# A change to a kernel

A Trainium2 kernel in raw Bass. Each change is traced through the code before it is run; then its result is given, and at the end why.

## The inputs

From the reference program:

~~~python
kernel_name = 'mk_hybrid_d1_jaxref_r8_c911b9'
~~~

The reference program's inputs, by name, type and shape:

~~~text
L0_attn_a_x: float32 [4, 512, 256]
L0_attn_a_norm_w: float32 [256]
L0_attn_a_in_proj_w: float32 [512, 256]
L0_attn_a_conv_w: float32 [4, 256, 256]
L0_attn_a_conv_b: float32 [256]
L0_attn_a_x_proj_w: float32 [96, 256]
L0_attn_a_dt_proj_w: float32 [256, 64]
L0_attn_a_dt_proj_b: float32 [256]
L0_attn_a_A_log: float32 [256, 16]
L0_attn_a_D: float32 [256]
L0_attn_a_out_proj_w: float32 [256, 256]
L0_attn_b_W_in: float32 [256, 1312]
L0_attn_b_A_log: float32 [64]
L0_attn_b_dt_bias: float32 [64]
L0_attn_b_B_norm_bias: float32 [1, 64]
L0_attn_b_C_norm_bias: float32 [1, 64]
L0_attn_b_W_out: float32 [512, 256]
L0_ffn_router_w: float32 [256, 8]
L0_ffn_router_b: float32 [8]
L0_ffn_expert_w: float32 [8, 256, 256]
L0_ffn_expert_b: float32 [8, 256]
L0_ffn_proj_w: float32 [256, 256]
L0_ffn_proj_b: float32 [256]
L0_ffn_norm_w: float32 [256]
~~~

## The kernel

This version passes the check below. Parts that the changes do not touch are left out, as marked.

~~~python
from contextlib import ExitStack
import concourse.bass as bass
import numpy as np
# ... lines 4 to 9 stand in the diff
P = 128
NB = 4
T = 512
D = 256
KD = D // P
TB = T // P
NT = NB * TB
LN_EPS = 1e-5
class Chain:
    def __init__(self, eng, sem, per):
        self.eng, self.sem, self.per, self.base, self.k = eng, sem, per, 0, 0
# ... lines 21 to 27 left out
        assert self.k == self.per, (self.k, self.per)
def bc_last(ap, n):
# ... lines 30 to 36 stand in the diff
    Z = (6, 10)
    with ExitStack() as ctx:
        def sb(name, shape, dt=F32):
            return ctx.enter_context(nc.sbuf_tensor("m_" + name, shape, dt))
        def ps(name, shape):
            return ctx.enter_context(nc.psum_tensor("m_" + name, shape, F32))
        def sem(name):
            return ctx.enter_context(nc.semaphore("m_" + name))
# ... lines 45 to 49 left out
        norm_w = sb("norm_w", [P, KD])
# ... lines 51 to 63 left out
        half = sb("half", [P, TB])
# ... lines 65 to 74 left out
        sp_l = sb("sp_l", [P, KD, T])
        sz = sb("sz", [P, 2, KD, T])
        xs = sb("xs", [P, 2, KD, T])
        delta = sb("delta", [P, 2, KD, T])
        u = sb("u", [P, 2, KD, T])
        bc3 = sb("bc3", [3 * 2 * NS, 2, T], BF16)
# ... lines 81 to 89 stand in the diff
        Bps = ps("Bps", [P, 2, T])
        Cps = ps("Cps", [P, 2, T])
# ... lines 92 to 100 left out
        s_bs = sem("bias_step")
# ... lines 102 to 135 left out
        s_g = sem("g_ready")
# ... lines 137 to 141 left out
        def is_first(b):
            return isinstance(b, int) and b == 0
# ... lines 144 to 146 left out
        def _(sp):
            xv = x_dram.rearrange("b (t p) d -> b p t d", p=P)
            sp.dma_start(x_res[:, 0:TB, :], xv[0]).then_inc(s_x0, 16)
# ... lines 150 to 152 left out
            def rows(dst, src, sem):
                sp.dma_start(dst[:], src.rearrange("(k p) n -> p k n", p=P)).then_inc(sem, 16)
            column(norm_w, w["norm_w"], s_wn)
            rows(w_in, w["in_proj_w"], s_wi)
            sp.dma_start(w_conv[:], w["conv_w"].rearrange("j (k p) n -> p j k n", p=P)).then_inc(s_wc, 16)
            column(conv_b, w["conv_b"], s_wc)
            rows(w_xp, w["x_proj_w"], s_wx)
            sp.dma_start(w_dt[:], w["dt_proj_w"]).then_inc(s_wd, 16)
# ... lines 161 to 171 stand in the diff
            nc.gpsimd.memset(half[:], -0.5).then_inc(s_half, 1)
            nc.gpsimd.memset(eps[:], LN_EPS).then_inc(s_half, 1)
            pool.wait_ge(s_half, 2)
            chain.link(nc.gpsimd.memset(ident[:], 0.0))
            nc.gpsimd.affine_select(out=ident[:], in_=ident[:], compare_op=ALU.not_equal, fill=1.0, base=0,
# ... lines 177 to 179 left out
            def scales(b):
                pool_chain.begin(b)
                pool.wait_ge(s_var, b + 1)
                if not is_first(b):
                    pool.wait_ge(s_h, b)
                pool_chain.link(nc.gpsimd.tensor_tensor(ms[:], var[:], eps[:], ALU.add))
                pool_chain.link(nc.gpsimd.tensor_tensor(rstd[:], ms[:], half[:], ALU.pow))
                pool_chain.link(nc.gpsimd.tensor_tensor(ms[:], var[:], rstd[:], ALU.mult))
                pool_chain.link(nc.gpsimd.tensor_tensor(ms[:], ms[:], rstd[:], ALU.mult))
                pool_chain.link(nc.gpsimd.tensor_tensor(ms[:], ms[:], eps[:], ALU.add))
                pool_chain.link(nc.gpsimd.tensor_tensor(r2[:], ms[:], half[:], ALU.pow))
                nc.gpsimd.tensor_tensor(r2[:], r2[:], rstd[:], ALU.mult).then_inc(s_r2, 1)
                pool_chain.end()
            def residual(b, rows):
                pool.wait_ge(s_xn, b + 1)
                pool.wait_ge(s_h, b + 1)
# ... lines 196 to 201 stand in the diff
                ins = nc.gpsimd.affine_select(out=sel[:], in_=sel[:], compare_op=ALU.not_equal, fill=1.0,
                                              base=-2 * NS * part, pattern=[[-1, 2 * NS], [0, P]],
                                              channel_multiplier=1)
                if part < 2:
# ... lines 206 to 211 stand in the diff
        @block.tensor
        def _(pe):
# ... lines 214 to 266 left out
            pieces = {3: transposes,
# ... lines 268 to 294 left out
            def out_proj(b, fronts):
                pe.wait_ge(s_g, b + 1)
# ... lines 297 to 305 left out
            def sequence(b, ahead):
                for n in range(NS):
# ... lines 308 to 323 left out
                    if ahead and n in pieces:
                        pieces[n](b + 1)
                if not ahead:
                    accumulate(b, NS - 1)
# ... lines 328 to 335 stand in the diff
            broadcast_C(0, 0)
# ... lines 337 to 342 left out
        def _(act):
            def take_hT(b):
                if is_first(b):
                    act.wait_ge(s_wn, 16)
                for k in range(KD):
                    act.wait_ge(s_full, full(b, HT + k))
                    nc.scalar.activation(hT[:, k, :], front[(HT + k) % 2][:], ACT.Copy,
                                         scale=norm_w[:, k:k + 1]).then_inc(s_hT, 1)
            def take_xc(b, k):
                act.wait_ge(s_full, full(b, XC + k))
                nc.scalar.activation(xc[:, k, CT - 1:], front[(XC + k) % 2][:], ACT.Copy).then_inc(s_xc, 1)
            def take_z(b, k):
                act.wait_ge(s_full, full(b, Z[k]))
                nc.scalar.activation(sz[:, b % 2, k, :], front[Z[k] % 2][:], ACT.Silu).then_inc(s_sz, 1)
            def take_conv(b, k):
# ... lines 358 to 360 left out
                nc.scalar.activation(xs[:, b % 2, k, :], front[(CV + k) % 2][:], ACT.Silu,
                                     bias=conv_b[:, k:k + 1]).then_inc(s_xs, 1)
            def take_dlow(b):
                act.wait_ge(s_full, full(b, DBC))
                nc.scalar.activation(dlow[:], front[DBC % 2][0:R, :], ACT.Copy).then_inc(s_dlow, 1)
            def softplus(b):
# ... lines 367 to 369 left out
                nc.scalar.activation(sp_l[:], sp_e[:], ACT.Ln, bias=1.0).then_inc(s_spl, 1)
            pieces = {5: take_hT, 6: lambda b: take_xc(b, 0), 7: lambda b: take_xc(b, 1),
                      9: lambda b: take_conv(b, 0), 11: lambda b: (take_conv(b, 1), take_z(b, 0)),
                      13: take_dlow, 15: softplus}
            def sequence(b, ahead):
                for n in range(NS):
# ... lines 376 to 380 left out
                    for m in range(KD):
                        ins = nc.scalar.activation(dA[:, step % 3, m, :], delta[:, b % 2, m, :], ACT.Exp,
                                                   scale=a_neg[:, m, n:n + 1])
                    ins.then_inc(s_dA, 1)
                    if n == 1:
# ... lines 386 to 393 stand in the diff
            sequence(0, True)
# ... lines 395 to 398 left out
        def _(dve):
# ... lines 400 to 427 left out
            def split_bc(b):
# ... lines 429 to 434 left out
                nc.vector.tensor_tensor(bc3[2 * n:3 * n, b % 2, :], rest[n:2 * n, :], bc3[n:2 * n, b % 2, :],
                                        ALU.subtract).then_inc(s_bc3, 1)
# ... lines 437 to 452 left out
            pieces = {0: statistics, 2: normalise, 12: split_bc, 13: softplus_in}
# ... lines 454 to 460 left out
            def gate(b):
                dve.wait_ge(s_hcu, NS * (b + 1))
                for m in range(KD):
                    ins = nc.vector.scalar_tensor_tensor(y2[:, m, :], xs[:, b % 2, m, :], d_skip[:, m:m + 1],
                                                         yps[:, m, :], ALU.mult, ALU.add)
# ... lines 466 to 472 stand in the diff
                    dve.wait_ge(s_o, KD * b + j + 1)
                    rows = x_res[:, bass.ds(TB * b + 2 * j, 2), :]
                    nc.vector.tensor_tensor(rows, rows, front[1 - j][:].rearrange("p (t d) -> p t d", t=2),
                                            ALU.add).then_inc(s_xo, 1)
            def sequence(b, ahead):
                for n in range(NS):
# ... lines 479 to 500 left out
                    if ahead and n in pieces:
                        pieces[n](b + 1)
                if not ahead:
                    gate(b)
# ... lines 505 to 514 stand in the diff
            dve.wait_ge(s_wa, 32)
            sequence(0, True)
# ... lines 517 to 519 left out
class FfnBiases:
    def __init__(self, nc, ctx, w):
        E = w["router_w"].shape[1]
        self.w, self.E = w, E
        self.PB, self.RB = E * D, E * D + D
        self.n = E * D + D + E
        self.parts = ctx.enter_context(nc.sbuf_tensor("bias_parts", [96, self.n], BF16))
        self.loaded = ctx.enter_context(nc.semaphore("biases_loaded"))
        self.ready = ctx.enter_context(nc.semaphore("bias_parts_cleared"))
        self.whole = None
    def load(self, sp):
        w, PB, RB = self.w, self.PB, self.RB
        sp.dma_start(self.whole[0:1, 0:PB], w["expert_b"].rearrange("e d -> (e d)").unsqueeze(0)).then_inc(self.loaded, 16)
        sp.dma_start(self.whole[0:1, PB:RB], w["proj_b"].unsqueeze(0)).then_inc(self.loaded, 16)
        sp.dma_start(self.whole[0:1, RB:], w["router_b"].unsqueeze(0)).then_inc(self.loaded, 16)
def split_bias(nc, dve, bias, step):
    whole, parts = bias.whole, bias.parts
    dve.wait_ge(bias.loaded, 48)
    dve.wait_ge(bias.ready, 1)
    nc.vector.tensor_copy(parts[0:1], whole[0:1]).then_inc(step, 1)
    dve.wait_ge(step, 1)
    nc.vector.tensor_tensor(whole[32:33], whole[0:1], parts[0:1], ALU.subtract).then_inc(step, 1)
    dve.wait_ge(step, 2)
    nc.vector.tensor_copy(parts[32:33], whole[32:33]).then_inc(step, 1)
    dve.wait_ge(step, 3)
    nc.vector.tensor_tensor(parts[64:65], whole[32:33], parts[32:33], ALU.subtract)
class FfnSignals:
    EB = 2
    def __init__(self, nc, ctx, w):
        E = w["router_w"].shape[1]
        self.experts = [ctx.enter_context(nc.semaphore(f"experts_{j}_loaded")) for j in range(E // self.EB)]
# ... lines 551 to 590 stand in the diff
        eps = sb("eps", [P, TB])
        rms_eps = sb("rms_eps", [P, 1])
# ... lines 593 to 595 left out
        mv = sb("mv", [P, TB, 2])
        ve = sb("ve", [P, TB])
# ... lines 598 to 603 stand in the diff
        rank = sb("rank", [P, 2, E])
        picked = sb("picked", [P, E])
        mid = sb("mid", [P, 2])
        th = sb("th", [P, 2, E])
        wt = sb("wt", [P, E])
        gate = sb("gate", [P, 2, E])
# ... lines 610 to 614 left out
        ss = sb("ss", [P, 2])
# ... lines 616 to 618 left out
        hps = ps("hps", [P, NBANK, EB * D])
        zps = ps("zps", [P, KD, P])
        rps = ps("rps", [P, 2, E])
        cps = ps("cps", [P, KD, P])
        ops = ps("ops", [P, D])
        s_const = sem("constants_ready")
        s_var = sem("var_ready")
        s_rstd = sem("rstd_ready")
        s_pool = sem("pool_step")
# ... lines 628 to 633 stand in the diff
        s_th = sem("tanh_ready")
        s_gate = sem("gate_ready")
        s_h = sem("experts_full")
        s_s = sem("silu_ready")
# ... lines 638 to 647 left out
        def is_first(t):
            return isinstance(t, int) and t == 0
        @block.sync
        def _(sp):
            if load_now:
                weights.load(sp)
        @block.gpsimd
        def _(pool):
            nc.gpsimd.memset(half[:], -0.5).then_inc(s_const, 1)
            nc.gpsimd.memset(eps[:], LN_EPS).then_inc(s_const, 1)
# ... lines 658 to 665 stand in the diff
            def scales(g):
                pool.wait_ge(s_var, g + 1)
                chain.link(nc.gpsimd.tensor_tensor(ve[:], mv[:, :, 1], eps[:], ALU.add))
                nc.gpsimd.tensor_tensor(rstd[:], ve[:], half[:], ALU.pow).then_inc(s_rstd, 1)
            def rms(tile, q):
# ... lines 671 to 673 left out
                nc.gpsimd.tensor_tensor(rr[:, q:q + 1], ms[:, q:q + 1], half[:, 0:1], ALU.pow).then_inc(s_rr, 1)
# ... lines 675 to 690 left out
        def _(pe):
            def turn_z(tile, q):
                pe.wait_ge(s_z, tile + 1)
                if not is_first(tile):
                    pe.wait_ge(s_zT, tile)
# ... lines 696 to 698 left out
            def router(tile, q):
                pe.wait_ge(s_zT, tile + 1)
                if is_first(tile):
                    pe.wait_ge(signals.router, LOADED)
                for k in range(KD):
                    nc.tensor.matmul(rps[:, q, :], zT[:, q, k, :], w_r[:, k, :], start=(k == 0), stop=False)
                nc.tensor.matmul(rps[:, q, :], ones[:], bias3[:, RB:], start=False, stop=True).then_inc(s_r, 1)
            def experts(tile, q, j):
# ... lines 707 to 718 stand in the diff
                for k in range(KD):
                    mm = nc.tensor.transpose(cps[:, k, :], acc[:, q, k * P:(k + 1) * P], ident[:])
                mm.then_inc(s_ct, 1)
            def project(tile, q):
# ... lines 723 to 725 left out
                else:
                    pe.wait_ge(signals.proj, LOADED)
                for k in range(KD):
                    nc.tensor.matmul(ops[:], cT[:, q, k, :], w_p[:, k, :], start=(k == 0), stop=False)
                nc.tensor.matmul(ops[:], ones[:], bias3[:, PB:RB], start=False, stop=True).then_inc(s_o, 1)
            def group(g, last):
                for t in range(TB):
# ... lines 733 to 735 left out
                    for j in range(NBANK):
                        experts(tile, q, j)
                        if j == 1 and not (last and t == TB - 1):
# ... lines 739 to 741 left out
                        if j == 3 and started:
                            project(tile - 1, (t - 1) % 2)
# ... lines 744 to 750 stand in the diff
                group(g, False)
            group(NB - 1, True)
        @block.scalar
# ... lines 754 to 759 stand in the diff
                nc.scalar.activation(th[:, q, :], lg[:, q, :], ACT.Tanh, bias=mid[:, q:q + 1],
                                     scale=-2.0).then_inc(s_th, 1)
            def silu(tile, q, j):
                act.wait_ge(s_h, NBANK * tile + j + 1)
# ... lines 764 to 775 stand in the diff
                    tile, q = TB * g + t, t % 2
                    started = not (is_first(g) and t == 0)
# ... lines 778 to 796 left out
        def _(dve):
# ... lines 798 to 806 left out
            def normalise(tile, t, g):
                if t == 0:
                    dve.wait_ge(s_rstd, g + 1)
# ... lines 810 to 815 stand in the diff
                nc.vector.tensor_tensor(above[:], other, own, ALU.is_lt)
                chain.link(nc.vector.tensor_tensor(equal[:], other, own, ALU.is_equal))
                chain.link(nc.vector.tensor_tensor(equal[:], equal[:], before[:], ALU.mult))
                chain.link(nc.vector.tensor_tensor(above[:], above[:], equal[:], ALU.add))
                chain.link(nc.vector.tensor_reduce(rank[:, q, :], above[:], AX, ALU.add))
                nc.vector.scalar_tensor_tensor(picked[:], rank[:, q, :], 2.0, lg[:, q, :], ALU.is_lt, ALU.mult,
                                               accum_out=mid[:, q:q + 1]).then_inc(s_mid, 1)
            def weigh(tile, q):
                dve.wait_ge(s_th, tile + 1)
# ... lines 825 to 835 stand in the diff
                        ins = nc.vector.tensor_scalar(acc[:, q, :], s[:, q, e, :], gate[:, q, e:e + 1], None,
                                                      ALU.mult)
                    else:
                        ins = nc.vector.scalar_tensor_tensor(acc[:, q, :], s[:, q, e, :], gate[:, q, e:e + 1],
                                                             acc[:, q, :], ALU.mult, ALU.add)
                    if e < E - 1:
                        chain.link(ins)
                ins.then_inc(s_acc, 1)
            def add_input(tile, q, t):
                dve.wait_ge(s_o, tile + 1)
                nc.vector.tensor_tensor(y[:, q, :], ops[:], z[:, t, :], ALU.add).then_inc(s_y, 1)
            def finish(tile, q):
                dve.wait_ge(s_rr, tile + 1)
                if is_first(tile):
                    dve.wait_ge(signals.norm, LOADED)
# ... lines 851 to 853 left out
                nc.vector.tensor_tensor(x_res[:, tile, :], x_res[:, tile, :], o[:, q, :], ALU.add).then_inc(s_x, 1)
            def group(g, last):
                chain.begin(g)
                chain.base = chain.base + 1
                for t in range(TB):
                    tile, q = TB * g + t, t % 2
                    started = not (is_first(g) and t == 0)
                    if not (last and t == TB - 1):
                        normalise(tile + 1, (t + 1) % TB, g + (t + 1) // TB)
                    if t == TB - 2 and not last:
                        statistics(g + 1)
                    route(tile, q)
# ... lines 866 to 872 stand in the diff
                    finish(tile - 1, (t - 1) % 2)
                    add_input(tile, q, t)
                    finish(tile, q)
# ... lines 876 to 885 stand in the diff
        H, DI, NS = w["A_log"].shape[0], w["W_out"].shape[0], w["B_norm_bias"].shape[1]
        self.w_in = ctx.enter_context(nc.sbuf_tensor("s_w_in", [P, KD, w["W_in"].shape[1]], F32))
        self.w_out = ctx.enter_context(nc.sbuf_tensor("s_w_out", [P, DI // P, D], F32))
        self.row = ctx.enter_context(nc.sbuf_tensor("s_row", [P, 2 * H + 2 * NS], F32))
        self.H, self.NS = H, NS
        self.loaded = ctx.enter_context(nc.semaphore("s_weights_loaded"))
        self.n_loads = 5 + KD
    def load(self, sp):
        w, row, H, NS, loaded = self.w, self.row, self.H, self.NS, self.loaded
        for n, name in enumerate(("A_log", "dt_bias")):
            sp.dma_start(row[:, n * H:(n + 1) * H], w[name].partition_broadcast(P)).then_inc(loaded, 16)
        for n, name in enumerate(("B_norm_bias", "C_norm_bias")):
            sp.dma_start(row[:, 2 * H + n * NS:2 * H + (n + 1) * NS],
                         w[name].rearrange("g n -> (g n)").partition_broadcast(P)).then_inc(loaded, 16)
        for k in range(KD):
            sp.dma_start(self.w_in[:, k], w["W_in"][k * P:(k + 1) * P, :]).then_inc(loaded, 16)
        sp.dma_start(self.w_out[:], w["W_out"].rearrange("(g p) n -> p g n", p=P)).then_inc(loaded, 16)
def phase_ssd(nc, x_res, ident, weights):
    w, w_in, w_out, row = weights.w, weights.w_in, weights.w_out, weights.row
    H = w["A_log"].shape[0]
    DI = w["W_out"].shape[0]
    HP = DI // H
    NS = w["B_norm_bias"].shape[1]
# ... lines 909 to 913 left out
    NG = DI // P
    ST = NG
# ... lines 916 to 920 left out
    with ExitStack() as ctx:
        def sb(name, shape, dt=F32):
            return ctx.enter_context(nc.sbuf_tensor("s_" + name, shape, dt))
        def ps(name, shape):
            return ctx.enter_context(nc.psum_tensor("s_" + name, shape, F32))
        def sem(name):
            return ctx.enter_context(nc.semaphore("s_" + name))
# ... lines 928 to 931 left out
        half = sb("half", [P, 2 * TB])
# ... lines 933 to 935 left out
        ones = sb("ones", [P, P])
        tri = sb("tri", [P, P])
        tri_c = sb("tri_c", [P, NC, Q])
        after = sb("after", [P, NC, Q])
# ... lines 940 to 951 left out
        zT = sb("zT", [P, KD, T])
# ... lines 953 to 994 left out
        y2 = sb("y2", [P, NG, P])
# ... lines 996 to 1006 left out
        s_const = sem("constants_ready")
# ... lines 1008 to 1015 left out
        s_zT = sem("zT_ready")
# ... lines 1017 to 1025 left out
        s_g = sem("g_ready")
# ... lines 1027 to 1057 left out
        ZT, RE, XP, CUM, QS, WC, BCT, CBT, HC, EC = 0, 2, 6, 11, 12, 13, 17, 18, 19, 20
        ZP = (10, 14, 15, 16)
# ... lines 1060 to 1066 left out
        def is_first(n):
            return isinstance(n, int) and n == 0
# ... lines 1069 to 1075 left out
        def _(pool):
# ... lines 1077 to 1085 left out
            def scales(b):
                chain.begin(b)
                pool.wait_ge(s_var, b + 1)
                chain.link(nc.gpsimd.tensor_tensor(ve[:], mv[:, :, 1], eps[:], ALU.add))
                nc.gpsimd.tensor_tensor(rstd[:], ve[:], half[:, 0:TB], ALU.pow).then_inc(s_rstd, 1)
# ... lines 1091 to 1158 left out
        def _(pe):
            def claim(b, use):
                last = use - 2 if is_first(b) else use - 1
# ... lines 1162 to 1167 left out
            def turn_zn(b, k):
                pe.wait_ge(s_zn, b + 1)
                bank = claim(b, ZT + k)
# ... lines 1171 to 1173 left out
            def token_proj(b, t, use, cols):
                bank = claim(b, use)
# ... lines 1176 to 1185 left out
            def project_z(b, g):
                bank = claim(b, ZP[g])
# ... lines 1188 to 1207 left out
            def turn_bc(b):
                pe.wait_ge(s_br, b + 1)
                bank = claim(b, BCT)
# ... lines 1211 to 1214 left out
            def c_dot_b(b):
                pe.wait_ge(s_bT, 4 * (b + 1))
                bank = claim(b, CBT)
# ... lines 1218 to 1222 left out
            def running_decay(b):
                bank = claim(b, HC)
# ... lines 1225 to 1234 left out
            pieces = {(2, 0): lambda b: turn_zn(b, 0), (2, 1): lambda b: turn_zn(b, 1),
# ... lines 1236 to 1318 left out
            def sequence(b, ahead):
                for t in range(TB):
                    tile = TB * b + t
                    started = not (is_first(b) and t == 0)
                    for j in range(ST):
                        piece = [pieces.get((ST * t + j, i)) if ahead else None for i in range(2)]
# ... lines 1325 to 1363 left out
        def _(act):
# ... lines 1365 to 1396 left out
            def take_bc(b):
                act.wait_ge(s_f, full(b, BCT))
                bank = front(b, BCT)
# ... lines 1400 to 1411 left out
            pieces = {(2, 0): lambda b: take_zT(b, 0), (2, 1): lambda b: take_zT(b, 1),
# ... lines 1413 to 1435 left out
            def square(tile):
                act.wait_ge(s_y, tile + 1)
                if not is_first(tile):
                    act.wait_ge(s_tail, tile)
                nc.scalar.activation(y2[:], y[:], ACT.Square).then_inc(s_y2, 1)
            def sequence(b, ahead):
                for t in range(TB):
                    tile = TB * b + t
                    started = not (is_first(b) and t == 0)
                    for j in range(ST):
                        piece = [pieces.get((ST * t + j, i)) if ahead else None for i in range(2)]
# ... lines 1447 to 1467 left out
        def _(dve):
# ... lines 1469 to 1522 left out
            def rotate(b):
# ... lines 1524 to 1532 left out
                nc.vector.tensor_tensor(br[:, :, :, NR:], rt[:, 2], rt[:, 3], ALU.add).then_inc(s_br, 1)
# ... lines 1534 to 1574 left out
            def carry_states(b, tile, t, pair):
# ... lines 1576 to 1585 left out
                for c in range(NC):
                    for i in range(2):
# ... lines 1588 to 1592 left out
                        nc.vector.scalar_tensor_tensor(st[:, g, (slot + 1) % (2 * NC), :], st[:, g, slot, :],
                                                       ecs[:, b % 2, g, at:at + 1], sps[:, i, c, :], ALU.mult,
                                                       ALU.add).then_inc(s_rs, 1)
            def combine(b, tile, t):
                dve.wait_ge(s_yo, tile + 1)
                nc.vector.tensor_tensor(y[:], ops[:], ecs[:, b % 2, :, t * P:(t + 1) * P],
                                        ALU.mult).then_inc(s_t1, 1)
                dve.wait_ge(s_t1, tile + 1)
                dve.wait_ge(s_Y, ST * (tile + 1))
                if not is_first(tile):
                    dve.wait_ge(s_tail, tile)
                nc.vector.tensor_tensor(y[:], yps[:, t % 2], y[:], ALU.add).then_inc(s_y, 1)
                dve.wait_ge(s_y, tile + 1)
                dve.wait_ge(s_sz, NG * (b + 1))
                nc.vector.tensor_tensor(gT[:], y[:], szT[:, b % 2, :, t * P:(t + 1) * P], ALU.mult).then_inc(s_gT, 1)
            def mean_square(tile):
                dve.wait_ge(s_tail, tile + 1)
                nc.vector.tensor_scalar(ms[:], mps[:, D:D + 1], 1.0 / DI, RMS_EPS, ALU.mult, ALU.add).then_inc(s_ms, 1)
            def update(tile):
                dve.wait_ge(s_rr, tile + 1)
                nc.vector.scalar_tensor_tensor(x_res[:, tile, :], mps[:, 0:D], rr[:], x_res[:, tile, :], ALU.mult,
                                               ALU.add).then_inc(s_x, 1)
            pieces = {(0, 1): statistics, (1, 0): normalise, (5, 0): raw, (7, 1): rates,
                      (8, 1): lambda b: (angles(b), seen_later(b)), (11, 1): rotate, (12, 1): mask_cb}
            def sequence(b, ahead):
                for t in range(TB):
                    tile = TB * b + t
                    for j in range(ST):
                        piece = [pieces.get((ST * t + j, i)) if ahead else None for i in range(2)]
# ... lines 1622 to 1645 left out
            dve.wait_ge(weights.loaded, 16 * weights.n_loads)
            dve.wait_ge(s_const, NCONST)
            nc.vector.tensor_tensor(strict.rearrange("p c t -> p (c t)"), tri_c[:].rearrange("p c t -> p (c t)"),
                                    ident[:], ALU.subtract).then_inc(s_mask, 1)
            dve.wait_ge(s_mask, 1)
            nc.vector.tensor_reduce(mask_st[:], strict.rearrange("p c t -> p t c"), AX, ALU.add).then_inc(s_mask, 1)
            nc.vector.tensor_reduce(mask_rs[:], after[:].rearrange("p c t -> p t c"), AX, ALU.add).then_inc(s_mask, 1)
# ... lines 1653 to 1656 left out
            for piece in pieces.values():
                if piece not in (statistics, normalise):
                    piece(0)
            prepare(0, 0, 0)
            sequence(0, True)
# ... lines 1662 to 1668 stand in the diff
        a = {n[len("L0_attn_a_"):]: v for n, v in ins.items() if n.startswith("L0_attn_a_")}
        s = {n[len("L0_attn_b_"):]: v for n, v in ins.items() if n.startswith("L0_attn_b_")}
# ... lines 1671 to 1688 stand in the diff
        def _(sp):
            sp.dma_start(out.rearrange("b (t p) d -> p (b t) d", p=P), x_res[:]).then_inc(stored, 16)
            sp.wait_ge(stored, 16)
_TURNED = ("L0_attn_a_in_proj_w", "L0_attn_a_x_proj_w", "L0_attn_a_dt_proj_w", "L0_attn_a_out_proj_w")
def kernel(**inputs):
# ... lines 1694 to 1698 left out
    arrays, aps = {}, {}
    for name, value in inputs.items():
        a = np.asarray(value)
        a = np.ascontiguousarray(a.T if name in _TURNED else a)
# ... lines 1703 to 1708 stand in the diff
~~~

## The check

Each version is built for the chip and then run in the instruction-level simulator with its race detector on. The run must end, and the outputs must be finite and agree with the reference within bounds. A version can fail by a data race, a semaphore race, a deadlock, NaN or inf, wrong values, a read of memory that it has not written, or a refusal by the build. The simulator fills memory that was never written with NaN and refuses most reads of bytes that still belong to an earlier tile. The race detector takes semaphore waits and drains, with what follows from them, as order. Queue order serves between TensorE's matmuls and transposes, except in the row-tile case below; on another engine it does not order a compute instruction's write after an earlier compute instruction's read, whatever the distance. It also counts as data races, when nothing orders them, two engines on one PSUM bank and 32-partition quadrant, reads included; two matmuls from different row tiles of one tiling mode into one bank and quadrant; and two Pool instructions in which different Q7 cores both read or both write the same 16 partitions, the cores being counted from each operand's start partition. A wait on an engine's compute instruction covers its earlier compute instructions. Most reads of SBUF or PSUM bytes last written under another tensor's name are refused, padding included.

## Change 1, to the kernel above

~~~diff
--- before.py
+++ after.py
@@ -4,6 +4,7 @@
 from concourse import mybir
 F32 = mybir.dt.float32
 BF16 = mybir.dt.bfloat16
+F16 = mybir.dt.float16
 ALU = mybir.AluOpType
 ACT = mybir.ActivationFunctionType
 AX = mybir.AxisListType.X
@@ -30,7 +31,7 @@
     return ap.unsqueeze(len(ap.shape)).to_broadcast(list(ap.shape) + [n])
 def bc_mid(ap, n):
     return ap.unsqueeze(1).to_broadcast([ap.shape[0], n] + list(ap.shape[1:]))
-def phase_mamba(nc, x_res, ident, w, x_dram, load_later, bias):
+def phase_mamba(nc, x_res, ident, w, x_dram, load_later, bias, split):
     NS, R = 16, 64
     CT = 4
     HT, XC, CV, DBC, DT, NF = 0, 2, 4, 7, 8, 11
@@ -81,9 +82,10 @@
         dA = sb("dA", [P, 3, KD, T])
         bx = sb("bx", [P, 2, KD, T])
         hs = sb("hs", [P, 2, KD, T])
-        hc = sb("hc", [P, 3, KD, T])
+        place = split.whole[:].rearrange("p j k e n -> p (j k e n)")
+        hc = place[:, 0:3 * KD * T].rearrange("p (i k t) -> p i k t", i=3, k=KD)
         y2 = sb("y2", [P, KD, T])
-        g = sb("g", [P, KD, T])
+        g = place[:, 3 * KD * T:4 * KD * T].rearrange("p (k t) -> p k t", k=KD)
         bias.whole = sb("bias_whole", [33, bias.n])
         front = [ps(f"front{j}", [P, T]) for j in range(2)]
         yps = ps("yps", [P, KD, T])
@@ -161,11 +163,13 @@
             column(dt_b, w["dt_proj_b"], s_wd)
             rows(a_log, w["A_log"], s_wa)
             column(d_skip, w["D"], s_wa)
+            split.load(sp)
+            bias.load(sp)
             for b in range(1, NB):
                 sp.dma_start(x_res[:, b * TB:(b + 1) * TB, :], xv[b]).then_inc(s_x, 16)
             rows(w_out, w["out_proj_w"], s_wo)
-            bias.load(sp)
             load_later(sp)
+            split.keep(sp)
         @block.gpsimd
         def _(pool):
             chain = Chain(pool, s_pool, 4)
@@ -196,6 +200,7 @@
                 nc.gpsimd.tensor_tensor(rows, rows, xn[:], ALU.add).then_inc(s_res, 1)
             scales(0)
             residual(0, x_res[:, 0:TB, :])
+            split.constants()
             nc.gpsimd.memset(bias.parts[:], 0.0).then_inc(bias.ready, 1)
             chain.link(nc.gpsimd.memset(sel[:], 0.0))
             for part in range(3):
@@ -206,6 +211,7 @@
                     chain.link(ins)
             ins.then_inc(s_sel, 1)
             chain.end()
+            split.take_root(pool)
             with pool.Fori(1, NB) as b:
                 scales(b)
                 residual(b, x_res[:, bass.ds(TB * b, TB), :])
@@ -328,8 +334,10 @@
                     out_proj(b, NB)
             pe.wait_ge(s_id, 1)
             pe.wait_ge(s_pad, 1)
-            for piece in pieces.values():
+            for n, piece in pieces.items():
                 piece(0)
+                if n == 7:
+                    split.add_up(pe, Bps[:, 0, :])
             pe.wait_ge(s_sel, 1)
             broadcast_B(0, 0)
             broadcast_B(0, 1)
@@ -386,8 +394,12 @@
                         take_z(b, 1)
                     if ahead and n in pieces:
                         pieces[n](b + 1)
-            for piece in pieces.values():
+            for n, piece in pieces.items():
                 piece(0)
+                if n == 7:
+                    split.square(act)
+                if n == 9:
+                    split.high(act)
             act.wait_ge(s_wa, 32)
             nc.scalar.activation(a_exp[:], a_log[:], ACT.Exp).then_inc(s_ae, 1)
             act.wait_ge(s_a, 1)
@@ -466,7 +478,7 @@
                 ins.then_inc(s_y2, 1)
                 dve.wait_ge(s_y2, b + 1)
                 dve.wait_ge(s_sz, KD * (b + 1))
-                nc.vector.tensor_tensor(g[:], y2[:], sz[:, b % 2], ALU.mult).then_inc(s_g, 1)
+                nc.vector.tensor_tensor(g, y2[:], sz[:, b % 2], ALU.mult).then_inc(s_g, 1)
             def add_output(b):
                 dve.wait_ge(s_res, b + 1)
                 for j in range(KD):
@@ -505,10 +517,16 @@
                     add_output(b)
             statistics(0)
             normalise(0)
-            split_bias(nc, dve, bias, s_bs)
+            split.take_total(dve, Bps[:, 0, :])
+            split.scales(dve)
+            split.low(dve, 0)
+            split.low(dve, 1)
             split_bc(0)
             softplus_in(0)
+            split.low(dve, 2)
+            split.low(dve, 3)
             step_size(0)
+            split_bias(nc, dve, bias, s_bs)
             inject(0, 0)
             dve.wait_ge(s_ae, 1)
             nc.vector.tensor_scalar(a_neg[:], a_exp[:], -1.0, None, ALU.mult).then_inc(s_a, 1)
@@ -551,40 +569,131 @@
         self.router = ctx.enter_context(nc.semaphore("router_loaded"))
         self.proj = ctx.enter_context(nc.semaphore("proj_loaded"))
         self.norm = ctx.enter_context(nc.semaphore("norm_loaded"))
+        self.whole_experts = ctx.enter_context(nc.semaphore("whole_experts_loaded"))
+        self.split = ctx.enter_context(nc.semaphore("experts_split"))
+        self.kept = ctx.enter_context(nc.semaphore("experts_kept"))
+class ExpertScale:
+    NORM, Z_UP = 2.0 ** 14, 2.0 ** 10
+    def __init__(self, nc, ctx):
+        self.back = ctx.enter_context(nc.sbuf_tensor("scale_back", [P, 1], F32))
 class FfnWeights:
-    def __init__(self, nc, ctx, w, signals, turn):
-        E = w["router_w"].shape[1]
-        self.w, self.signals, self.turn = w, signals, turn
-        def sb(name, shape):
-            return ctx.enter_context(nc.sbuf_tensor(f"f{turn}_{name}", shape, F32))
-        self.w_e = sb("w_e", [P, KD, E, D])
+    def __init__(self, nc, ctx, w, signals, kept, turn):
+        E, EB = w["router_w"].shape[1], signals.EB
+        self.w, self.signals, self.kept, self.turn = w, signals, kept, turn
+        def sb(name, shape, dt=F32):
+            return ctx.enter_context(nc.sbuf_tensor(f"f{turn}_{name}", shape, dt))
+        self.parts = sb("parts", [P, E // EB, 2, KD, EB * D], F16)
         self.w_r = sb("w_r", [P, KD, E])
         self.w_p = sb("w_p", [P, KD, D])
         self.norm_w = sb("norm_w", [P, D])
     def load(self, sp):
-        w, signals, EB = self.w, self.signals, self.signals.EB
+        w, signals = self.w, self.signals
         sp.dma_start(self.w_r[:], w["router_w"].rearrange("(k p) e -> p k e", p=P)).then_inc(signals.router, 16)
-        for j, loaded in enumerate(signals.experts):
-            for k in range(KD):
-                sp.dma_start(self.w_e[:, k, EB * j:EB * (j + 1)],
-                             w["expert_w"].rearrange("e (k p) n -> k p e n", p=P)[k, :, EB * j:EB * (j + 1)]
-                             ).then_inc(loaded, 16)
+        if self.turn == 2:
+            for j, loaded in enumerate(signals.experts):
+                sp.dma_start(self.parts[:, j], self.kept[j]).then_inc(loaded, 16)
         sp.dma_start(self.w_p[:], w["proj_w"].rearrange("(k p) n -> p k n", p=P)).then_inc(signals.proj, 16)
         sp.dma_start(self.norm_w[:], w["norm_w"].partition_broadcast(P)).then_inc(signals.norm, 16)
-def phase_ffn(nc, x_res, ident, bias, weights, load_now, tag):
+class ExpertSplit:
+    def __init__(self, nc, ctx, weights, scale, bias):
+        self.nc, self.weights, self.scale, self.bias = nc, weights, scale, bias
+        self.signals, self.NB_ = weights.signals, len(weights.signals.experts)
+        E, EB = bias.E, weights.signals.EB
+        def sb(name, shape):
+            return ctx.enter_context(nc.sbuf_tensor("split_" + name, shape, F32))
+        def sem(name):
+            return ctx.enter_context(nc.semaphore("split_" + name))
+        self.whole = sb("whole", [P, E // EB, KD, EB, D])
+        self.squares = sb("squares", [P, E // EB])
+        self.ones = sb("ones", [P, P])
+        self.total = sb("total", [P, 1])
+        self.root = sb("root", [P, 1])
+        self.half = sb("half", [P, 1])
+        self.up = sb("up", [P, 1])
+        self.up_all = sb("up_all", [P, 1])
+        self.s_const = sem("constants_ready")
+        self.s_sq = sem("squares_ready")
+        self.s_sum = sem("sum_full")
+        self.s_step = sem("vector_step")
+        self.s_root = sem("root_ready")
+        self.s_hi = sem("hi_ready")
+    def load(self, sp):
+        for j in range(self.NB_):
+            for k in range(KD):
+                e = slice(j * self.signals.EB, (j + 1) * self.signals.EB)
+                sp.dma_start(self.whole[:, j, k], self.weights.w["expert_w"].rearrange(
+                    "e (k p) n -> k p e n", p=P)[k, :, e]).then_inc(self.signals.whole_experts, 16)
+    def keep(self, sp):
+        sp.wait_ge(self.signals.split, self.NB_)
+        for j in range(self.NB_):
+            sp.dma_start(self.weights.kept[j], self.weights.parts[:, j]).then_inc(self.signals.kept, 16)
+        sp.wait_ge(self.signals.kept, 16 * self.NB_)
+    def constants(self):
+        self.nc.gpsimd.memset(self.ones[:], 1.0).then_inc(self.s_const, 1)
+        self.nc.gpsimd.memset(self.half[:], -0.5).then_inc(self.s_const, 1)
+    def square(self, act):
+        act.wait_ge(self.signals.whole_experts, 16 * self.NB_ * KD)
+        for j in range(self.NB_):
+            ins = self.nc.scalar.activation(
+                self.weights.parts[:, j, 0].rearrange("p k n -> p (k n)"),
+                self.whole[:, j].rearrange("p k e n -> p (k e n)"), ACT.Square, accum_out=self.squares[:, j:j + 1])
+        ins.then_inc(self.s_sq, 1)
+    def add_up(self, pe, bank):
+        pe.wait_ge(self.s_const, 2)
+        pe.wait_ge(self.s_sq, 1)
+        self.nc.tensor.matmul(bank[:, 0:self.NB_], self.ones[:], self.squares[:], start=True,
+                              stop=True).then_inc(self.s_sum, 1)
+        self.bank = bank
+    def take_total(self, dve, bank):
+        dve.wait_ge(self.s_sum, 1)
+        self.nc.vector.tensor_reduce(self.total[:], bank[:, 0:self.NB_], AX, ALU.add).then_inc(self.s_step, 1)
+        dve.wait_ge(self.s_step, 1)
+        self.nc.vector.tensor_scalar(self.total[:], self.total[:], 1e-30, None, ALU.max).then_inc(self.s_step, 1)
+    def take_root(self, pool):
+        pool.wait_ge(self.s_const, 2)
+        pool.wait_ge(self.s_step, 2)
+        self.nc.gpsimd.tensor_tensor(self.root[:], self.total[:], self.half[:], ALU.pow).then_inc(self.s_root, 1)
+    def scales(self, dve):
+        norm, z_up = self.scale.NORM, self.scale.Z_UP
+        dve.wait_ge(self.s_root, 1)
+        self.nc.vector.scalar_tensor_tensor(self.scale.back[:], self.total[:], 1.0 / (norm * z_up), self.root[:],
+                                            ALU.mult, ALU.mult)
+        self.nc.vector.tensor_scalar(self.up_all[:], self.root[:], norm * z_up, None, ALU.mult)
+        self.nc.vector.tensor_scalar(self.up[:], self.root[:], norm, None, ALU.mult).then_inc(self.s_step, 1)
+        dve.wait_ge(self.s_step, 3)
+        dve.wait_ge(self.bias.loaded, 48)
+        experts = self.bias.whole[0:1, 0:self.bias.PB]
+        self.nc.vector.tensor_scalar(experts, experts, self.up_all[0:1], None, ALU.mult).then_inc(self.s_step, 1)
+        dve.wait_ge(self.s_step, 4)
+    def high(self, act):
+        act.wait_ge(self.s_step, 3)
+        for j in range(self.NB_):
+            self.nc.scalar.activation(self.weights.parts[:, j, 0].rearrange("p k n -> p (k n)"),
+                                      self.whole[:, j].rearrange("p k e n -> p (k e n)"), ACT.Copy,
+                                      scale=self.up[:]).then_inc(self.s_hi, 1)
+    def low(self, dve, j):
+        dve.wait_ge(self.s_hi, j + 1)
+        self.nc.vector.scalar_tensor_tensor(
+            self.weights.parts[:, j, 1].rearrange("p k n -> p (k n)"),
+            self.whole[:, j].rearrange("p k e n -> p (k e n)"), self.up[:],
+            self.weights.parts[:, j, 0].rearrange("p k n -> p (k n)"), ALU.mult,
+            ALU.subtract).then_inc(self.signals.split, 1)
+def phase_ffn(nc, x_res, ident, bias, weights, scale, load_now, tag):
     RMS_EPS = 1e-6
     E, EB = bias.E, weights.signals.EB
     signals, LOADED = weights.signals, 16 * weights.turn
     NBANK = E // EB
+    used = []
     PB, RB, bias3 = bias.PB, bias.RB, bias.parts
-    w_e, w_r, w_p, norm_w = weights.w_e, weights.w_r, weights.w_p, weights.norm_w
+    w_r, w_p, norm_w = weights.w_r, weights.w_p, weights.norm_w
     with ExitStack() as ctx:
         def sb(name, shape, dt=F32):
             return ctx.enter_context(nc.sbuf_tensor(tag + name, shape, dt))
         def ps(name, shape):
             return ctx.enter_context(nc.psum_tensor(tag + name, shape, F32))
         def sem(name):
-            return ctx.enter_context(nc.semaphore(tag + name))
+            used.append(nc.alloc_semaphore(name=tag + name))
+            return used[-1]
         ones = sb("ones", [96, P], BF16)
         before = sb("before", [P, E, E])
         half = sb("half", [P, TB])
@@ -598,6 +707,8 @@
         rstd = sb("rstd", [P, TB])
         z = sb("z", [P, TB, D])
         zT = sb("zT", [P, 2, KD, P])
+        zh = sb("zh", [P, 2, KD, P], F16)
+        zl = sb("zl", [P, 2, KD, P], F16)
         lg = sb("lg", [P, 2, E])
         above = sb("above", [P, E, E])
         equal = sb("equal", [P, E, E])
@@ -628,6 +739,7 @@
         s_z = sem("z_ready")
         s_zt = sem("z_turned")
         s_zT = sem("zT_ready")
+        s_zl = sem("zl_ready")
         s_r = sem("logits_full")
         s_v = sem("vector_step")
         s_mid = sem("mid_ready")
@@ -658,8 +770,10 @@
             nc.gpsimd.memset(rms_eps[:], RMS_EPS).then_inc(s_const, 1)
             nc.gpsimd.memset(per_d[:], 1.0 / D).then_inc(s_const, 1)
             nc.gpsimd.memset(ones[:], 1.0).then_inc(s_const, 1)
+            nc.gpsimd.memset(ss[:], 0.0).then_inc(s_const, 1)
+            nc.gpsimd.memset(mid[:], 0.0).then_inc(s_const, 1)
             nc.gpsimd.memset(before[:], 1.0).then_inc(s_const, 1)
-            pool.wait_ge(s_const, 6)
+            pool.wait_ge(s_const, 8)
             nc.gpsimd.affine_select(out=before[:], in_=before[:], compare_op=ALU.is_gt, fill=0.0, base=0,
                                     pattern=[[1, E], [-1, E]], channel_multiplier=0).then_inc(s_const, 1)
             chain = Chain(pool, s_pool, 1 + 2 * TB)
@@ -707,12 +821,15 @@
                 if not is_first(tile):
                     pe.wait_ge(s_s, NBANK * tile + j - NBANK + 1)
                 else:
-                    pe.wait_ge(signals.experts[j], LOADED * KD)
+                    if load_now:
+                        pe.wait_ge(signals.experts[j], 16)
+                if j == 0:
+                    pe.wait_ge(s_zl, tile + 1)
                 cols = slice(EB * D * j, EB * D * (j + 1))
                 for k in range(KD):
-                    nc.tensor.matmul(hps[:, j, :], zT[:, q, k, :],
-                                     w_e[:, k, EB * j:EB * (j + 1), :].rearrange("p e n -> p (e n)"),
-                                     start=(k == 0), stop=False)
+                    for z_part, w_part in ((zh, 0), (zh, 1), (zl, 0)):
+                        nc.tensor.matmul(hps[:, j, :], z_part[:, q, k, :], weights.parts[:, j, w_part, k, :],
+                                         start=(k == 0 and z_part is zh and w_part == 0), stop=False)
                 nc.tensor.matmul(hps[:, j, :], ones[:], bias3[:, cols], start=False, stop=True).then_inc(s_h, 1)
             def turn_combined(tile, q):
                 pe.wait_ge(s_acc, tile + 1)
@@ -744,7 +861,7 @@
                 if last:
                     turn_combined(tile, q)
                     project(tile, q)
-            pe.wait_ge(s_const, 7)
+            pe.wait_ge(s_const, 9)
             turn_z(0, 0)
             group(0, False)
             with pe.Fori(1, NB - 1) as g:
@@ -754,6 +871,7 @@
         def _(act):
             def take_zT(tile, q):
                 act.wait_ge(s_zt, tile + 1)
+                nc.scalar.activation(zh[:, q], zps[:], ACT.Copy, scale=scale.Z_UP)
                 nc.scalar.activation(zT[:, q], zps[:], ACT.Copy).then_inc(s_zT, 1)
             def tanh(tile, q):
                 act.wait_ge(s_mid, tile + 1)
@@ -764,12 +882,14 @@
                 if not (isinstance(tile, int) and tile < 2):
                     act.wait_ge(s_acc, tile - 1)
                 nc.scalar.activation(s[:, q, EB * j:EB * (j + 1), :].rearrange("p e n -> p (e n)"),
-                                     hps[:, j, :], ACT.Silu).then_inc(s_s, 1)
+                                     hps[:, j, :], ACT.Silu, scale=scale.back[:]).then_inc(s_s, 1)
             def take_cT(tile, q):
                 act.wait_ge(s_ct, tile + 1)
                 nc.scalar.activation(cT[:, q], cps[:], ACT.Copy).then_inc(s_cT, 1)
             def square(tile, q):
                 act.wait_ge(s_y, tile + 1)
+                if is_first(tile):
+                    act.wait_ge(s_const, 9)
                 nc.scalar.activation(sq[:], y[:, q, :], ACT.Square, accum_out=ss[:, q:q + 1]).then_inc(s_ss, 1)
             def group(g, last):
                 for t in range(TB):
@@ -810,6 +930,8 @@
                 nc.vector.tensor_scalar(z[:, t, :], x_res[:, tile, :], mv[:, t, 0:1], rstd[:, t:t + 1],
                                         ALU.subtract, ALU.mult).then_inc(s_z, 1)
             def route(tile, q):
+                if is_first(tile):
+                    dve.wait_ge(s_const, 9)
                 dve.wait_ge(s_r, tile + 1)
                 chain.link(nc.vector.tensor_scalar(lg[:, q, :], rps[:, q, :], -0.5, None, ALU.mult))
                 other, own = bc_mid(lg[:, q, :], E), bc_last(lg[:, q, :], E)
@@ -825,11 +947,17 @@
                 chain.link(nc.vector.tensor_scalar(wt[:], th[:, q, :], 0.5, 0.5, ALU.mult, ALU.add))
                 nc.vector.scalar_tensor_tensor(gate[:, q, :], rank[:, q, :], 2.0, wt[:], ALU.is_lt,
                                                ALU.mult).then_inc(s_gate, 1)
-            def combine(tile, q):
+            def rest_of_z(tile, q):
+                dve.wait_ge(s_zT, tile + 1)
+                nc.vector.scalar_tensor_tensor(zl[:, q], zT[:, q], scale.Z_UP, zh[:, q], ALU.mult,
+                                               ALU.subtract).then_inc(s_zl, 1)
+            def combine(tile, q, ahead):
                 if not (isinstance(tile, int) and tile < 2):
                     dve.wait_ge(s_ct, tile - 1)
                 dve.wait_ge(s_gate, tile + 1)
                 for e in range(E):
+                    if e == 2 * EB and ahead:
+                        rest_of_z(tile + 1, 1 - q)
                     if e % EB == 0:
                         dve.wait_ge(s_s, NBANK * tile + e // EB + 1)
                     if e == 0:
@@ -866,7 +994,7 @@
                     if not (is_first(g) and t < 2):
                         finish(tile - 2, q)
                     weigh(tile, q)
-                    combine(tile, q)
+                    combine(tile, q, not (last and t == TB - 1))
                     if started:
                         add_input(tile - 1, (t - 1) % 2, (t - 1) % TB)
                 if last:
@@ -876,10 +1004,13 @@
             chain.begin(0)
             statistics(0)
             normalise(0, 0, 0)
+            rest_of_z(0, 0)
             group(0, False)
             with dve.Fori(1, NB - 1) as g:
                 group(g, False)
             group(NB - 1, True)
+    nc.clear_and_free_semaphores(used)
+    nc.all_engine_barrier()
 class SsdWeights:
     def __init__(self, nc, ctx, w):
         self.w = w
@@ -1662,7 +1793,7 @@
             with dve.Fori(1, NB - 1) as b:
                 sequence(b, True)
             sequence(NB - 1, False)
-def hybrid_block(nc, ins, out):
+def hybrid_block(nc, ins, kept, out):
     with ExitStack() as ctx:
         x_res = ctx.enter_context(nc.sbuf_tensor("x_res", [P, NT, D], F32))
         ident = ctx.enter_context(nc.sbuf_tensor("ident", [P, P], F32))
@@ -1671,18 +1802,21 @@
         f = {n[len("L0_ffn_"):]: v for n, v in ins.items() if n.startswith("L0_ffn_")}
         bias = FfnBiases(nc, ctx, f)
         signals = FfnSignals(nc, ctx, f)
+        scale = ExpertScale(nc, ctx)
         with ExitStack() as before_ffn2:
             ssd = SsdWeights(nc, before_ffn2, s)
             with ExitStack() as before_ssd:
-                ffn1 = FfnWeights(nc, before_ssd, f, signals, 1)
+                ffn1 = FfnWeights(nc, before_ssd, f, signals, kept, 1)
                 def load_later(sp):
                     ffn1.load(sp)
                     ssd.load(sp)
-                phase_mamba(nc, x_res, ident, a, a["x"], load_later, bias)
-                phase_ffn(nc, x_res, ident, bias, ffn1, False, "f1_")
+                with ExitStack() as first:
+                    split = ExpertSplit(nc, first, ffn1, scale, bias)
+                    phase_mamba(nc, x_res, ident, a, a["x"], load_later, bias, split)
+                phase_ffn(nc, x_res, ident, bias, ffn1, scale, False, "f1_")
             phase_ssd(nc, x_res, ident, ssd)
-        ffn2 = FfnWeights(nc, ctx, f, signals, 2)
-        phase_ffn(nc, x_res, ident, bias, ffn2, True, "f2_")
+        ffn2 = FfnWeights(nc, ctx, f, signals, kept, 2)
+        phase_ffn(nc, x_res, ident, bias, ffn2, scale, True, "f2_")
         stored = ctx.enter_context(nc.semaphore("stored"))
         block = ctx.enter_context(nc.Block())
         @block.sync
@@ -1703,6 +1837,8 @@
         arrays["in_" + name] = a
         aps[name] = nc.dram_tensor("in_" + name, a.shape, mb.dt.from_np(a.dtype), kind="ExternalInput").ap()
     out = nc.dram_tensor("out_x", (NB, T, D), F32, kind="ExternalOutput").ap()
-    hybrid_block(nc, aps, out)
+    E = inputs["L0_ffn_expert_w"].shape[0]
+    kept = nc.dram_tensor("kept", (E // FfnSignals.EB, P, 2, KD, FfnSignals.EB * D), F16, kind="Internal").ap()
+    hybrid_block(nc, aps, kept, out)
     r = run_bass_kernel_spmd(nc, [arrays], core_ids=[0])
     return r.results[0]["out_x"]
~~~

### Trace

1. Hunks in order.
   - F16 alias; `phase_mamba` gains `split`.
   - `hc` and `g` become views of `split.whole`.
   - Sync queue: `split.load`, then `bias.load` earlier; `split.keep` last.
   - Pool: `constants`, `take_root`. PE: `add_up` into `Bps[:, 0, :]`. ACT: `square` after piece 7, `high` after piece 9.
   - DVE: `take_total`, `scales`, `low` 0 to 3; `split_bias` moves after `step_size(0)`.
   - `w_e` becomes fp16 `parts`; new DRAM tensor `kept`; new sems `whole_experts`, `split`, `kept`; `ExpertSplit`, `ExpertScale`.
   - `phase_ffn`: alloc and clear of sems, `zh`, `zl`, `s_zl`, memsets of `ss` and `mid`, `s_const` 6→8 and 7→9, three matmuls per k, `rest_of_z`, Silu scale.
   - `hybrid_block` and `kernel` pass the new objects.

2. Shapes. `low` is called for j = 0..3 and PE tests `j == 3`, so E = 8, EB = 2, NBANK = 4. `whole` per partition is 4*2*2*256 = 4096 floats. `hc` takes 3*2*512 = 3072 and `g` takes 3072..4096: the exact end, in bounds. `parts` is 4*2*2*512 fp16 = 16384 B, equal to old `w_e` (8*512*4). `whole` is 16384 B, equal to old `hc` + `g`. Growth in the first phase is `ones` (512 B), `zh`/`zl` being later, plus small columns. The total cannot be formed from printed lines.

3. Can startup deadlock? Sync has no wait before `keep`, so all loads issue. ACT `square` waits `whole_experts` for 16*4*2 = 128; eight DMAs of 16 give 128. PE `add_up` waits `s_const` 2 (Pool, after `residual(0)`, which waits only for `s_xn` and `s_h` of block 0) and `s_sq` 1 (after ACT's pieces 5, 6, 7). DVE `take_total` follows `normalise(0)` and waits `s_sum`. It gives `s_step` 1, 2; Pool `take_root` waits 2, gives `s_root`; DVE `scales` gives `s_step` 3; ACT `high` after piece 9 waits 3. DVE needs nothing from ACT past `square` up to there, and ACT piece 9 needs only PE's conv. `low(0)`, `low(1)` need `s_hi` 2, which ACT gives without further DVE help. No cycle in what is printed. PE's key 7 is in left-out lines; if absent, `add_up` would never run. The dictionary's middle is not shown.

4. Bank of `Bps[:, 0, :]`: PE writes, DVE reduces after `s_sum`, then PE `broadcast_B(0, 0)` overwrites it. That broadcast needs `bc3`, whose producer `split_bc(0)` increments `s_bc3` on DVE after `take_total`; a wait on it covers the earlier read. PE's wait line for it is left out, but the broadcast's operand comes from that producer.

5. `total`: written, wait 1, clamped in place, increment 2. Pool reads after 2; DVE `scales` reads after `s_root`, which follows 2. `back`, `up_all`, `up` are all covered by `s_step` 3 before the in-place product on `bias.whole`, which also waits `loaded` 48. Then `s_step` 4 is waited, so `split_bias` reads finished data. Only columns 0..PB are scaled, so `proj_b` and `router_b` keep their values.

6. Is `parts[:, j, 0]` written twice unordered? `square` writes it, `high` writes it after `s_step` 3, and that chain passes through `s_sq`. Ordered. `low(j)` waits `s_hi` j+1 before reading.

7. The aliasing is the sharpest spot: `hc`/`g` writes fall on bytes that `low` and `high` read. The queue does not order a DVE write after an earlier DVE read. After `low(3)` comes `split_bias`, with `dve.wait_ge(step, 1)` on a copy issued later than `low(3)`; that wait covers `low(3)` and its `s_hi` 4, thus ACT's reads too. The sequence with `hc` starts after. The name is `split_whole` throughout, so no foreign-name read. The exact writer lines of `hc` are left out; Pool's loop holds only `scales` and `residual`, and PE cannot write SBUF.

8. `keep`: waits `split` 4, which comes from all four `low`s (covering ACT's halves), stores four slabs of [128, 2, 2, 512], waits 64 on `kept`. Turn 2 loads them after that, PE waits 16 per bank. In turn 1 PE has no wait, but `parts` was finished before Sync's `kept` wait in the previous block. The block's ending is not printed.

9. Arithmetic. PSUM holds (z*2^10)(w*2^14*root) plus bias*root*2^24; `back` is total*root/2^24 = sqrt(total)/2^24. These cancel. |w|*root is at most 1, so at most 16384 in fp16; |z| is at most 16 after the norm, so at most 16384. Dropped `zl`*`wl` is about 2^-22 relative. Start is set only for k = 0, `zh`, part 0; later writes accumulate, as the Trainium skill's PSUM page states for matmuls without `first_mm`.

10. Is `zh`/`zl` reuse safe, and does `rest_of_z` block? ACT writes `zh` before `zT`, so `s_zT` covers both. Tile 0: `rest_of_z(0, 0)` waits 1, PE `experts(0, 0, 0)` waits `s_zl` 1. Tile 5 (q = 1): DVE at e = 4 has waited `s_s` 4*5+2 = 22, so PE ran `experts(5, 1)`, hence all of tile 4, whose `zl[:, 0]` is now overwritten for tile 6. ACT's `zh[:, 0]` rewrite waits `s_zt` 7, a PE transpose after tile 4's matmuls, which themselves waited `s_zl` 5 and so DVE's read. Last tile: `ahead` is false, no wait for tile 16. For liveness DVE waits `s_zT` tile+2 while `add_input(tile - 1)` is still to come; ACT's `square(tile - 1)` waits for it. If ACT placed that square ahead of `take_zT(tile + 1)` there would be a cycle. ACT's group order is left out; PE turns z at j = 1, while `project(tile - 1)` comes at j = 3, which points to `take_zT` first.

11. `s_const`: half, eps, rms_eps, per_d, ones, ss, mid, before = 8, plus the select = 9. PE, DVE and ACT wait 9. Apart from Pool's wait for 8, any other wait on it is unprinted.

12. Does `accum_out=self.squares` need a prior value? The ScalarE tables page says the accumulator output adds the results in the engine's accumulator, not the destination. `ss` and `mid` get memsets, `squares` does not; it sits in a first-phase tensor with no earlier owner. The passing version wrote `ss` through `accum_out`, with no fill shown. A residual doubt stays here.

13. Semaphore clearing: `clear_and_free_semaphores(used)` stands after the `with` that holds the block, followed by `all_engine_barrier()`. Nothing in the phase waits on those afterwards, and new users come past the barrier.

14. Operands: pointer scales are fp32 [P, 1]; Pool touches only SBUF; the fp16 outputs are SBUF; both matmul operands are fp16, the bias pair both bf16.

15. Weighing: no printed line yields a certain fault. The riskiest access is the `hc` write over `split.whole`, closed by `dve.wait_ge(step, 1)` in the moved `split_bias`. Remaining doubts are ACT's unseen order, `squares` without a fill, and space. The forecast is that it should pass.

Verdict before the run: it passes the check (chance of passing: 75 in 100).

### Result

The version passed the check.

## Why change 1 passed

A near version failed with a semaphore race:

~~~text
SemaphoreRace: Activation (I-7034) increments semaphore 169:s_a_exp_ready from 0 to 1 but is not ordered after Pool (I-4699), which cleared it: on hardware the increment may land before that and be discarded.
~~~

From that version to this one:

~~~diff
--- before.py
+++ after.py
@@ -1011,4 +1011,5 @@
             group(NB - 1, True)
     nc.clear_and_free_semaphores(used)
+    nc.all_engine_barrier()
 class SsdWeights:
     def __init__(self, nc, ctx, w):
~~~

It could most easily have broken where the change takes over `phase_ffn`'s semaphores by hand. `sem` now calls `nc.alloc_semaphore`, and after the phase `nc.clear_and_free_semaphores(used)` clears them and returns their numbers. The next phase can then get those numbers.

`nc.all_engine_barrier()` keeps this right: no engine passes it until the clears are done, so no later increment can land before its clear.

The near version lacks only that line. Its message names an Activation instruction (I-7034) that increments semaphore 169, `s_a_exp_ready`, "but is not ordered after Pool (I-4699), which cleared it". The `s_` prefix is the one `phase_ssd` gives its semaphores, so the likely pair is the clear after the first `phase_ffn` and the next phase's increment.

The deciding rule, that an increment must be ordered after a clear of the same semaphore, comes from the check and the message. The architecture page of the Trainium skill supports it: engines run in parallel and synchronise only through semaphores. The message says that hardware may discard the increment; that loss is not run on a chip.

The kernel before the change has no explicit clear here; its semaphores were scoped by `ctx.enter_context(nc.semaphore(...))`.

The trace in hindsight. Step 13 decided it: it sets the clear after the block, quotes `all_engine_barrier()` and places new users past it. It does not say that freed numbers come back under other names, and step 15 ranked the `hc` alias as riskier instead.



Steps 3, 4, 7, 8, 10 and 11 rested partly on left-out lines: PE's key 7, the broadcast's wait, the writers of `hc`, the block's end, ACT's group order and other `s_const` waits. For the build and simulator, the pass settles that `add_up` ran, that ACT's order makes no cycle, that `squares` needs no fill and that space sufficed. Nothing of this was run on a chip.

To carry over. When a change clears and frees semaphores between phases, check that something orders every engine's next increment of a reused number after the clear; here only the all-engine barrier does so.
